# Phase-three pair gather on the Pool queue: how each token tile's row indices reach the indirect DMAs

A Trainium2 kernel in raw Bass, reviewed for correctness before it was run.

## The reference

~~~python
import numpy as np
import jax
import jax.numpy as jnp
def _softmax(x, axis=-1):
    return jax.nn.softmax(x, axis=axis)
def _gelu(x):
    return jax.nn.gelu(x, approximate=True)
def _silu(x):
    return jax.nn.silu(x)
def _sigmoid(x):
    return jax.nn.sigmoid(x)
def _layernorm(x, axis=-1, eps=1e-05):
    m = jnp.mean(x, axis=axis, keepdims=True)
    v = jnp.var(x, axis=axis, keepdims=True)
    return (x - m) / jnp.sqrt(v + eps)
def _scatter_add(tgt, idx, src, axis=0):
    return tgt.at[idx].add(src)
def _segment_sum(src, seg, n):
    return jax.ops.segment_sum(src, seg, n)
kernel_name = 'mk_lm_tower_d1_tok_ids1024_r4_c5c45f'
def setup_inputs(seed: int=0):
    np.random.seed(seed)
    _w = jnp.asarray
    def _rec_inputs():
        import jax
        import jax.numpy as jnp
        _rk = jax.random.key(seed)
        x = jax.random.randint(jax.random.fold_in(_rk, 1), (64, 128), 0, 12500, jnp.int32)
        return x
    x = _rec_inputs()
    def _L0_tok_setup():
        import jax, jax.numpy as jnp
        import numpy as np
        VOCAB = 12500
        EMBED_DIM = 256
        HALF = EMBED_DIM // 2
        BATCH, SEQ = (32, 512)
        key = jax.random.key(seed)
        ks = jax.random.split(key, 7)
        token_ids = jax.random.randint(ks[0], (BATCH, SEQ), 0, VOCAB)
        token_table = jax.random.normal(ks[1], (VOCAB, HALF), dtype=jnp.float32)
        op_table = jax.random.normal(ks[2], (10, HALF), dtype=jnp.float32)
        var_table = jax.random.normal(ks[3], (10, HALF), dtype=jnp.float32)
        const_table = jax.random.normal(ks[4], (10, HALF), dtype=jnp.float32)
        struct_table = jax.random.normal(ks[5], (10, HALF), dtype=jnp.float32)
        special_table = jax.random.normal(ks[6], (VOCAB - 40, HALF), dtype=jnp.float32)
        return {'token_ids': token_ids, 'token_table': token_table, 'op_table': op_table, 'var_table': var_table, 'const_table': const_table, 'struct_table': struct_table, 'special_table': special_table}
    _L0_tok_all = _L0_tok_setup()
    _L0_tok_in = {k: v for k, v in _L0_tok_all.items() if k in ('token_table', 'op_table', 'var_table', 'const_table', 'struct_table', 'special_table')}
    del _L0_tok_all
    def _L0_attn_setup():
        import jax, jax.numpy as jnp
        import numpy as np
        B, S, E, H = (4, 1024, 256, 16)
        D = E // H
        def _phi(x):
            return jax.nn.elu(x) + 1.0
        key = jax.random.key(seed)
        k1, k2, k3 = jax.random.split(key, 3)
        x = jax.random.normal(k1, (B, S, E), dtype=jnp.float32)
        W_qkv = jax.random.normal(k2, (E, 3 * E), dtype=jnp.float32) * E ** (-0.5)
        b_qkv = jnp.zeros((3 * E,), dtype=jnp.float32)
        W_proj = jax.random.normal(k3, (E, E), dtype=jnp.float32) * E ** (-0.5)
        b_proj = jnp.zeros((E,), dtype=jnp.float32)
        return {'x': x, 'W_qkv': W_qkv, 'b_qkv': b_qkv, 'W_proj': W_proj, 'b_proj': b_proj}
    _L0_attn_all = _L0_attn_setup()
    _L0_attn_in = {k: v for k, v in _L0_attn_all.items() if k in ('W_qkv', 'b_qkv', 'W_proj', 'b_proj')}
    del _L0_attn_all
    def _L0_ffn_setup():
        import jax, jax.numpy as jnp
        import numpy as np
        import math
        HID, HD, E, MIN_E = (256, 128, 16, 2)
        B, T = (4, 512)
        IS_CAUSAL = True
        def _l2norm(x, axis):
            return x / jnp.sqrt(jnp.sum(x * x, axis=axis, keepdims=True) + 1e-12)
        def _gating(hidden_states, sim_matrix, gates):
            b, t, c = hidden_states.shape
            flat = hidden_states.reshape(b * t, c)
            logits = _l2norm(flat, -1) @ _l2norm(sim_matrix, 0) - jax.nn.sigmoid(gates)
            gated = jax.nn.relu(logits)
            mask = (gated > 0).astype(gated.dtype)
            inactive = jnp.sum(mask, axis=1) == 0
            _, top_idx = jax.lax.top_k(logits, MIN_E)
            fb = jnp.sum(jax.nn.one_hot(top_idx, E, dtype=mask.dtype), axis=1)
            mask = mask + inactive[:, None].astype(mask.dtype) * fb
            masked = jnp.where(mask > 0, gated, -jnp.inf)
            probs = jax.nn.softmax(masked, axis=-1)
            return probs
        key = jax.random.key(seed)
        ks = jax.random.split(key, 6)
        a_qkv = math.sqrt(6.0 / (HID + HD))
        a_o = math.sqrt(6.0 / (HD + HID))
        return {'hidden_states': jax.random.normal(ks[0], (B, T, HID), jnp.float32), 'sim_matrix': jax.random.normal(ks[1], (HID, E), jnp.float32), 'gates': jnp.zeros((E,), jnp.float32), 'q_proj': jax.random.uniform(ks[2], (E, HID, HD), jnp.float32, -a_qkv, a_qkv), 'k_proj': jax.random.uniform(ks[3], (E, HID, HD), jnp.float32, -a_qkv, a_qkv), 'v_proj': jax.random.uniform(ks[4], (E, HID, HD), jnp.float32, -a_qkv, a_qkv), 'o_proj': jax.random.uniform(ks[5], (E, HD, HID), jnp.float32, -a_o, a_o)}
    _L0_ffn_all = _L0_ffn_setup()
    _L0_ffn_in = {k: v for k, v in _L0_ffn_all.items() if k in ('sim_matrix', 'gates', 'q_proj', 'k_proj', 'v_proj', 'o_proj')}
    del _L0_ffn_all
    return {'x': x, 'L0_tok_token_table': _L0_tok_in['token_table'], 'L0_tok_op_table': _L0_tok_in['op_table'], 'L0_tok_var_table': _L0_tok_in['var_table'], 'L0_tok_const_table': _L0_tok_in['const_table'], 'L0_tok_struct_table': _L0_tok_in['struct_table'], 'L0_tok_special_table': _L0_tok_in['special_table'], 'L0_attn_W_qkv': _L0_attn_in['W_qkv'], 'L0_attn_b_qkv': _L0_attn_in['b_qkv'], 'L0_attn_W_proj': _L0_attn_in['W_proj'], 'L0_attn_b_proj': _L0_attn_in['b_proj'], 'L0_ffn_sim_matrix': _L0_ffn_in['sim_matrix'], 'L0_ffn_gates': _L0_ffn_in['gates'], 'L0_ffn_q_proj': _L0_ffn_in['q_proj'], 'L0_ffn_k_proj': _L0_ffn_in['k_proj'], 'L0_ffn_v_proj': _L0_ffn_in['v_proj'], 'L0_ffn_o_proj': _L0_ffn_in['o_proj']}
def reference(x, L0_tok_token_table, L0_tok_op_table, L0_tok_var_table, L0_tok_const_table, L0_tok_struct_table, L0_tok_special_table, L0_attn_W_qkv, L0_attn_b_qkv, L0_attn_W_proj, L0_attn_b_proj, L0_ffn_sim_matrix, L0_ffn_gates, L0_ffn_q_proj, L0_ffn_k_proj, L0_ffn_v_proj, L0_ffn_o_proj):
    import jax
    import jax.numpy as jnp
    def _L0_tok_ref(token_ids, token_table, op_table, var_table, const_table, struct_table, special_table):
        import jax, jax.numpy as jnp
        import numpy as np
        VOCAB = 12500
        EMBED_DIM = 256
        HALF = EMBED_DIM // 2
        BATCH, SEQ = (32, 512)
        token_embeds = token_table[token_ids]
        cat_table = jnp.concatenate([op_table, var_table, const_table, struct_table, special_table], axis=0)
        category_embeds = cat_table[token_ids]
        return jnp.concatenate([token_embeds, category_embeds], axis=-1)
    def _L0_attn_ref(x, W_qkv, b_qkv, W_proj, b_proj):
        import jax, jax.numpy as jnp
        import numpy as np
        B, S, E, H = (4, 1024, 256, 16)
        D = E // H
        def _phi(x):
            return jax.nn.elu(x) + 1.0
        b, s, _ = x.shape
        qkv = (x @ W_qkv + b_qkv).reshape(b, s, 3, H, D)
        q, k, v = (qkv[:, :, 0], qkv[:, :, 1], qkv[:, :, 2])
        pq, pk = (_phi(q), _phi(k))
        kv = jnp.einsum('bshd,bshm->bhmd', pk, v)
        z = 1.0 / (jnp.einsum('bshd,bhd->bsh', pq, pk.sum(axis=1)) + 1e-06)
        attn = jnp.einsum('bshd,bhmd,bsh->bshm', pq, kv, z)
        attn = attn.reshape(b, s, H * D)
        _proj = attn @ W_proj + b_proj
        return attn
    def _L0_ffn_ref(hidden_states, sim_matrix, gates, q_proj, k_proj, v_proj, o_proj):
        import jax, jax.numpy as jnp
        import numpy as np
        import math
        HID, HD, E, MIN_E = (256, 128, 16, 2)
        B, T = (4, 512)
        IS_CAUSAL = True
        def _l2norm(x, axis):
            return x / jnp.sqrt(jnp.sum(x * x, axis=axis, keepdims=True) + 1e-12)
        def _gating(hidden_states, sim_matrix, gates):
            b, t, c = hidden_states.shape
            flat = hidden_states.reshape(b * t, c)
            logits = _l2norm(flat, -1) @ _l2norm(sim_matrix, 0) - jax.nn.sigmoid(gates)
            gated = jax.nn.relu(logits)
            mask = (gated > 0).astype(gated.dtype)
            inactive = jnp.sum(mask, axis=1) == 0
            _, top_idx = jax.lax.top_k(logits, MIN_E)
            fb = jnp.sum(jax.nn.one_hot(top_idx, E, dtype=mask.dtype), axis=1)
            mask = mask + inactive[:, None].astype(mask.dtype) * fb
            masked = jnp.where(mask > 0, gated, -jnp.inf)
            probs = jax.nn.softmax(masked, axis=-1)
            return probs
        b, t, c = hidden_states.shape
        rw = _gating(hidden_states, sim_matrix, gates).reshape(b, t, E)
        q = jnp.einsum('btc,ech,bte->bth', hidden_states, q_proj, rw)
        k = jnp.einsum('btc,ech,bte->bth', hidden_states, k_proj, rw)
        v = jnp.einsum('btc,ech,bte->bth', hidden_states, v_proj, rw)
        scale = 1.0 / math.sqrt(HD)
        scores = jnp.einsum('bqh,bkh->bqk', q, k) * scale
        if IS_CAUSAL:
            causal = jnp.tril(jnp.ones((t, t), dtype=bool))
            scores = jnp.where(causal[None], scores, -jnp.inf)
        attn = jax.nn.softmax(scores, axis=-1)
        ao = jnp.einsum('bqk,bkh->bqh', attn, v)
        out = jnp.einsum('bth,ehc,bte->btc', ao, o_proj, rw)
        return out
    h = _L0_tok_ref(x, L0_tok_token_table, L0_tok_op_table, L0_tok_var_table, L0_tok_const_table, L0_tok_struct_table, L0_tok_special_table)
    h = h + _L0_attn_ref(_layernorm(h, axis=-1), L0_attn_W_qkv, L0_attn_b_qkv, L0_attn_W_proj, L0_attn_b_proj)
    h = h + _L0_ffn_ref(_layernorm(h, axis=-1), L0_ffn_sim_matrix, L0_ffn_gates, L0_ffn_q_proj, L0_ffn_k_proj, L0_ffn_v_proj, L0_ffn_o_proj)
    return h
_drawn_inputs = setup_inputs
def setup_inputs(seed=0):
    import zlib
    import numpy as np
    out = dict(_drawn_inputs(seed))
    spreads = {'L0_attn_b_qkv': (0.0, 0.1), 'L0_attn_b_proj': (0.0, 0.1), 'L0_ffn_gates': (0.0, 0.1)}
    factors = {'L0_tok_op_table': 3.738,
     'L0_tok_var_table': 4.105,
     'L0_tok_const_table': 2.805,
     'L0_tok_struct_table': 3.463}
    for name, (base, spread) in spreads.items():
        noise = np.random.default_rng([zlib.crc32(name.encode()), seed]).standard_normal(out[name].shape)
        drawn = base * np.exp(spread * noise) if base else spread * noise
        out[name] = jnp.asarray(drawn.astype(out[name].dtype))
    for name, factor in factors.items():
        out[name] = (out[name] * factor).astype(out[name].dtype)
    return out
~~~

## The kernel before

This version passed the check below.

Parts that the change does not touch are left out, as marked.

~~~python
from contextlib import ExitStack
import concourse.bass as bass
from concourse import mybir
F32 = mybir.dt.float32
F32R = mybir.dt.float32r
I32 = mybir.dt.int32
U32 = mybir.dt.uint32
ALU = mybir.AluOpType
ACT = mybir.ActivationFunctionType
AX_X = mybir.AxisListType.X
P = 128
LN_EPS = 1e-5
NORM_EPS = 1e-12
DEN_EPS = 1e-6
MASKED = -1.0e30
P1_STEPS = ["ln1_stats", "ln1_moments", "ln2_stats", "ln2_moments", "roots_in", "roots", "centers", "x1_normed", "x1_turned", "x1_T", "x1_lo", "qk_product", "v_product", "qk_negative", "qk_exp", "v_copied",
            "phi", "phi_q_turned", "kv_product", "phi_q_T", "kv_masked", "attn_sums", "attn_den", "attn_z",
            "attn", "h2", "x2_normed", "x2_turned", "x2_T", "logits_product"]
GATE_STEPS = ["gate_scaled", "earlier_rows", "rank_product", "ranks", "position_index"]
P2_STEPS = ["pair_turned", "pair_hi", "pair_lo", "pair_product", "pair_copied"]
DENSE_STEPS = ["dense_stats", "dense_moments", "dense_eps", "dense_root", "dense_x2", "dense_turned", "dense_hi",
               "dense_lo"]
P3_STEPS = ["pair_picked", "first_row", "qkv_sum", "heads_turned", "heads_T", "scores",
            "scores_masked", "scores_negmax", "probs", "probs_rsum", "o_weights", "probs_turned", "probs_T", "ao_product",
            "aoT_hi", "aoT_lo", "v_sum", "out_sum"]
class Tile:
    def __init__(self, c, j=None, turns=None):
        self.c, self.j = c, j
        self.p, self.q = c % 2, c % 4
        self.t = c if j is None else j * 4 + c
        self.half = c // 2 if j is None else j * 2 + c // 2
        self.quarter = c // 4 if j is None else j + c // 4
        self.turns, self.eighth = turns, None
        if turns is not None or j is None:
            self.eighth = c // 8 if j is None else turns + c // 8
    def shift(self, k):
        return Tile(self.c + k, self.j, self.turns)
    @property
    def exists(self):
        return self.j is not None or self.c >= 0
    def inside(self, n):
        return self.j is not None or 0 <= self.c < n
def run(eng, step, first, last, low, high, turn=4):
    for c in range(first, low):
        step(Tile(c))
    with eng.Fori(0, (high + 1 - low) // turn) as j:
        for k in range(turn):
            step(Tile(low + k, j) if turn == 4 else Tile(low + k, j * 2, j))
    for c in range(high + 1, last + 1):
        step(Tile(c))
def build(nc, x_turned, embed, W_qkv, b_qkv, W_proj, b_proj, sim_matrix, gates, q_proj, k_proj, v_proj, o_proj, out):
    T, B = x_turned.shape
    C = embed.shape[1]
    CH = C // P
    E = gates.shape[0]
    HD = q_proj.shape[2]
    Y = 3 * HD
    D = 16
    HG = P // D
    G = C // P
    KVW = P + 2
    NUMW = P + HG
    HALF_SCALE = float(HD) ** -0.25
    REGION = (B + 1) * T
    PAIR_TILES = 2 * B + E
    WEIGHTS_FROM, DUMMIES_FROM = 7, 20
    QUAD = 4
    GROUPS = [(t, QUAD) for t in range(0, B - 8, QUAD)] + [(t, 2) for t in range(B - 8, B, 2)]
    N_ROOTS = B + 3
    N_X2, N_RAW = 10, 4
    LAST_STEP = B + 3
    TAIL_STEP = B - 3
    EARLY_TOKENS = B // 2
    EARLY = 2 * EARLY_TOKENS - E
    EARLY_Y = 6
    N_X = 11
    KEPT, LATE = 4, 16
    LATE_FROM = PAIR_TILES - LATE
    LATE_Y = LATE_FROM - 8
    SEGS = 2 * E + 1
    BIAS_LOW = 32
    OSLOT = E // 2
    POOL_SLOTS = (0, 3, 6)
    DVE_SLOTS = [s for s in range(OSLOT) if s not in POOL_SLOTS]
    N_POOLED = 2 * len(POOL_SLOTS) - 2
    assert T == P and HD == P and C == 2 * P and E == 16 and B == 4 * E and PAIR_TILES % 8 == 0
    assert EARLY <= 2 * EARLY_TOKENS - (E - 1) and EARLY % 24 == 0 and PAIR_TILES - EARLY <= P
    assert 2 * B - EARLY - KEPT * E >= LATE and (LATE_Y - EARLY) % 8 == 0 and KEPT == 4
    sorted_x = nc.dram_tensor("sorted_x", [E * REGION + E * P, C], F32, kind="Internal").ap()
    sorted_y = nc.dram_tensor("sorted_y", [PAIR_TILES * P, Y], F32, kind="Internal").ap()
    h2_rows = nc.dram_tensor("h2_rows", [B, T, C], F32, kind="Internal").ap()
    with ExitStack() as ctx:
        def sb(name, shape, dt=F32):
            return ctx.enter_context(nc.sbuf_tensor(name, shape, dt))
        def sem(name):
            return ctx.enter_context(nc.semaphore(name))
        def sems(name, n):
            return [sem(f"{name}{i}") for i in range(n)]
        ident = sb("ident", [P, P])
        x1T = sb("x1T", [P, C])
        causal, earlier = x1T[:, 0:P], x1T[:, P:2 * P]
        head_mask = sb("head_mask", [P, P])
        head_of_row = sb("head_of_row", [P, HG])
        ones = sb("ones", [P, P])
        ones_r = sb("ones_r", [P, P], F32R)
        earlier_r = sb("earlier_r", [P, P], F32R)
        ident_r = sb("ident_r", [P, P], F32R)
        causal_r = sb("causal_r", [P, P], F32R)
        zeros = sb("zeros", [P, C])
        minus_half = sb("minus_half", [P, E])
        eps = sb("eps", [P, 3])
        expert_no = sb("expert_no", [P, E])
        region_start = sb("region_start", [P, E])
# ... lines 114 to 118 left out
        gate_tmp = sb("gate_tmp", [P, E])
        ids = sb("ids", [P, B], U32)
        w_attn = sb("w_attn", [P, CH, 3 * C])
        wq = [sb(f"wq_{n}", [P, E, CH, Y], F32R) for n in ("hi", "lo")]
# ... lines 123 to 126 left out
        sim_inv = sb("sim_inv", [P, E])
        simn = sb("simn", [P, CH, E])
        h4 = sb("h4", [P, 4, C])
        h2 = [sb(f"h2_{p}", [P, C]) for p in range(2)]
        stats = sb("stats", [P, 4, 6])
        moments = sb("moments", [P, N_ROOTS, 2, 2])
        roots_in = sb("roots_in", [P, N_ROOTS, 3])
        roots = sb("roots", [P, N_ROOTS, 3])
        centers = sb("centers", [P, N_ROOTS, 2])
        x1 = sb("x1", [P, C])
        x2T = sb("x2T", [P, C])
        qk_neg = sb("qk_neg", [P, 2 * C])
        qk_e = sb("qk_e", [P, 2 * C])
        phi = sb("phi", [P, 2 * C])
        vx = sb("vx", [P, G, KVW])
        pqT = sb("pqT", [P, G, P])
        kvm = sb("kvm", [P, G, NUMW])
        den = sb("den", [P, G, HG])
        zden = sb("zden", [P, G, HG])
        attn = sb("attn", [P, C])
        scaled = sb("scaled", [P, QUAD, E])
        top_both = sb("top_both", [P, 2 * B * 8])
        top, top_at = [t.rearrange("p (b n) -> p b n", n=8) for t in (
            top_both[:, 0:B * 8], top_both[:, B * 8:2 * B * 8].bitcast(U32))]
        energy = sb("energy", [P, QUAD])
        is_one = sb("is_one", [P, QUAD, E])
        is_two = sb("is_two", [P, QUAD, E])
        top_two = sb("top_two", [P, QUAD, E], F32R)
        before_rows = sb("before_rows", [P, QUAD + 1, E], F32R)
        picked = sb("picked", [P, 2, QUAD, E])
        ranks = sb("ranks", [P, QUAD, E])
        next_row = sb("next_row", [P, E])
        counts = sb("counts", [P, E])
        third_max = sb("third_max", [P, 1])
        position_u = sb("position_u", [P, B, 2], U32)
        routing = sb("routing", [P, B, E])
        bias_raw = routing[:, :, :].rearrange("p b e -> p (b e)")[:, 0:3 * C]
        pair_w = sb("pair_w", [P, B, 2])
        pair_in_x = sb("pair_in_x", [P, B, 2])
        pair_at = sb("pair_at", [P, B, 2], U32)
        tab = sb("tab", [P, 2])
        tab_early = sb("tab_early", [P, 2])
        tiles_i = sb("tiles_i", [P, E], I32)
        tiles_f = sb("tiles_f", [P, E])
        tiles_cum = sb("tiles_cum", [P, E])
        before = sb("before", [P, E])
        used = sb("used", [P, E + 1])
        used_step = sb("used_step", [P, E])
        keep = sb("keep", [P, E])
        start = sb("start", [P, SEGS])
        later_start, late_start = start[:, 0:E], start[:, E + 1:SEGS]
        full = sb("full", [P, 2, E])
        n_full = sb("n_full", [P, 2])
        spare, late_cum = gate_tmp, sim_norm
        segs = sb("segs", [P, SEGS])
        segs_cum = sb("segs_cum", [P, SEGS])
        segs_before = sb("segs_before", [P, SEGS])
        offset = sb("offset", [P, SEGS])
        passed = sb("passed", [P, SEGS - 1])
        weight = sb("weight", [P, 2, SEGS - 1])
        weighted = picked[:, :, :, :].rearrange("p n t e -> p (n t e)")[:, 0:2 * (SEGS - 1)].rearrange(
            "p (n j) -> p n j", n=2)
        y_shift = sb("y_shift", [P, E, 3])
        y_step = sb("y_step", [P, 3 * E - 1])
        tab_tmp = sb("tab_tmp", [P, 4])
        tab_i = sb("tab_i", [1, 2, P], I32)
        early_i = sb("early_i", [1, 2, EARLY], I32)
        fill_i = sb("fill_i", [1, E // 2], I32)
        fill_at = sb("fill_at", [P, E // 2], U32)
        flag_f = sb("flag_f", [1, 1])
        flag_i = sb("flag_i", [1, 1], I32)
        row_x = sb("row_x", [P, 4, C])
        row_y = sb("row_y", [P, 4, Y])
        split = [[sb(f"split_{n}{q}", [P, CH, P], F32R) for n in ("hi", "lo")] for q in range(4)]
        raw_all = sb("raw", [P, N_RAW * C])
        raw = [raw_all[:, n * C:(n + 1) * C] for n in range(N_RAW)]
        y_flat = row_y[:, :, :].rearrange("p q y -> p (q y)")
        x2 = [y_flat[:, n * C:(n + 1) * C] for n in range(4 * Y // C)]
        x2_more = sb("x2_more", [P, (N_X2 - len(x2)) * C])
        x2 += [x2_more[:, n * C:(n + 1) * C] for n in range(N_X2 - len(x2))]
        h = [h4[:, q, :] for q in range(4)] + [row_x[:, q, :] for q in range(4)]
        x_buf = [h4[:, q, :] for q in range(4)] + [b[:, c * C:(c + 1) * C] for b in (phi, qk_neg, qk_e) for c in range(2)]
        x_buf += [x1[:, :]]
        y_buf = row_y, w_attn[:, :, :].rearrange("p c n -> p (c n)").rearrange("p (q y) -> p q y", y=Y)
        y_pair = [b[:, q:q + 2, :] for b in y_buf for q in (0, 2)]
        y_pair_raw = raw_all[:, 0:2 * Y].rearrange("p (q y) -> p q y", y=Y)
        y_pair_early = y_pair[2:4] + [y_pair_raw]
        y_pair_late = [y_pair_raw] + [b.rearrange("p (q y) -> p q y", y=Y) for b in (
            top_both[:, 0:2 * Y], x2_more[:, 0:2 * Y])]
        qkv = [w_attn[:, :, :].rearrange("p c n -> p (c n)")[:, q * Y:(q + 1) * Y] for q in range(4)]
        pair_now = [sb(f"pair_now{q}", [P, 2], U32) for q in range(4)]
        w_attn_s = [w[:, :, :].rearrange("p e c -> p (e c)")[:, 0:CH * 3 * C].rearrange("p (c n) -> p c n", c=CH)
                    for w in wo]
        x1T_s = [w[:, :, :].rearrange("p c t -> p (c t)") for w in split[0]]
        headsT = x1T[:, :].rearrange("p (a t) -> p a t", a=2)
        pr = attn[:, P:2 * P]
        score = attn[:, 0:P]
        prT = pqT[:, 0, :]
        acc_v = [[x1, x2[-1]], [qk_e[:, 0:C], qk_e[:, C:2 * C]]]
        acc_p = [x2T, qk_neg[:, 0:C]]
        wide = [b.rearrange("p (b e) -> p b e", e=E) for b in (
            h4[:, :, :].rearrange("p q c -> p (q c)"), row_x[:, :, :].rearrange("p q c -> p (q c)"),
            y_flat[:, 0:B * E], w_attn[:, :, :].rearrange("p c n -> p (c n)")[:, 0:B * E])]
        gates_shifted = wide[0]
        top_two_f = moments[:, :, :, :].rearrange("p r n m -> p (r n m)")[:, 0:2 * B].rearrange("p (b n) -> p b n", n=2)
        gap, gates_open = [centers[:, :, :].rearrange("p r n -> p (r n)")[:, n * B:(n + 1) * B] for n in range(2)]
        sneg = sb("sneg", [P, 1])
        psumm = sb("psumm", [P, 2])
        rwo = [sb(f"rwo{p}", [P, E]) for p in range(2)]
        o_part = [h4[:, 0:2, :], h4[:, 2:4, :],
                  phi[:, :].rearrange("p (j c) -> p j c", j=2)]
        aoT = [[w[:, 0, :] for w in split[p]] for p in range(2)]
        banks = [ctx.enter_context(nc.psum_tensor(f"bank{b}", [P, 512], F32)) for b in range(8)]
        ps_x1, ps_qk, ps_v, ps_pq, ps_kvb, ps_sumb, ps_x2, ps_gate = banks
        ps_kv = ps_kvb[:, 0:G * KVW].rearrange("p (g n) -> p g n", g=G)
        ps_sums = ps_sumb[:, 0:G * NUMW].rearrange("p (g n) -> p g n", g=G)
        ps_logits = [ps_gate[:, n * QUAD * E:(n + 1) * QUAD * E].rearrange("p (t e) -> p t e", e=E) for n in range(2)]
        ps_rank = ps_sumb[:, G * NUMW:G * NUMW + QUAD * E].rearrange("p (t e) -> p t e", e=E)
        ps_count = ps_sumb[:, G * NUMW + QUAD * E:G * NUMW + QUAD * E + E]
        ps_early = ps_sumb[0:1, G * NUMW + QUAD * E + E:G * NUMW + QUAD * E + E + 2 * EARLY]
        ps_tables = ps_x2[0:1, 0:3 * P]
        ps_turn, ps_y, ps_dense = banks[0:2], banks[2:5], banks[2:6]
        ps_o = banks[0:6]
        ps_heads, ps_score = banks[6][:, 0:2 * P], banks[6][:, 2 * P:3 * P]
        ps_prob, ps_ao = banks[7][:, 0:P], banks[7][:, P:2 * P]
        done = {s: sem(s) for s in P1_STEPS + GATE_STEPS + P2_STEPS + DENSE_STEPS + P3_STEPS}
        rows_gathered = sems("rows_gathered", 4)
        scattered = sems("scattered", N_X2)
        h2_stored = sems("h2_stored", 2)
        raw_loaded = sems("raw_loaded", N_RAW)
        weights_hi = sem("weights_hi")
        weights_lo = sem("weights_lo")
        weights_v = sem("weights_v")
        weights_a = sem("weights_a")
        routed = sem("routed")
        routed_v = sem("routed_v")
        bias_cleared = sem("bias_cleared")
        ids_loaded = sem("ids_loaded")
        inputs_loaded = sem("inputs_loaded")
        attn_loaded = sem("attn_loaded")
        dummies_zeroed = sem("dummies_zeroed")
        ident_ready = sem("ident_ready")
        moments_set = sem("moments_set")
        consts_base = sem("consts_base")
        consts_ready = sem("consts_ready")
        setup_v = sem("setup_v")
        setup_own = sem("setup_own")
        setup_p = sem("setup_p")
        setup_a = sem("setup_a")
        setup_t = sem("setup_t")
        table_v = sem("table_v")
        gate_own = sem("gate_own")
        table_t = sem("table_t")
        tables_ready = sem("tables_ready")
        fill_ready = sem("fill_ready")
        fill_own = sem("fill_own")
        regions_filled = sem("regions_filled")
        others_filled = sem("others_filled")
        pair_loaded = sems("pair_loaded", N_X)
        y_stored = sems("y_stored", 4)
        y_stored_late = sems("y_stored_late", 3)
        y_stored_early = sems("y_stored_early", EARLY_Y // 2)
        early_v = sem("early_v")
        early_ready = sem("early_ready")
        y_ready = sem("y_ready")
        dense_loaded = sem("dense_loaded")
        dense_product = sem("dense_product")
        dense_added = sem("dense_added")
        dense_stored = sem("dense_stored")
        pairs_placed = sem("pairs_placed")
        y_filled = sem("y_filled")
        pairs_gathered = sems("pairs_gathered", 2)
        h2_loaded = sems("h2_loaded", 2)
        stored = sems("stored", 2)
        o_product = sem("o_product")
        o_scaled = sem("o_scaled")
        o_pooled = sem("o_pooled")
        o_added = sem("o_added")
        N_CONSTS = 20
        EARLY_GROUP = EARLY_TOKENS // QUAD - 1
        N_EARLY_OPS, N_EARLY_TAB = 15, 9
# ... lines 308 to 457 left out
        def _(sp):
# ... lines 459 to 478 left out
            def load_pair(tile):
# ... lines 480 to 486 left out
                after(sp, "pair_turned", tile.shift(-N_X))
                sp.dma_start(x_buf[tile.c % N_X], sorted_x[bass.ds(rows[tile.q], P), :]
                             ).then_inc(pair_loaded[tile.c % N_X], 16)
            def store_pair(first):
# ... lines 491 to 513 left out
            for c in range(EARLY):
# ... lines 515 to 517 left out
                if 20 <= c < 20 + E and c % 2:
                    sp.dma_start(sorted_x[bass.ds(fills[(c - 20) // 2], P), :], zeros[:, :]
                                 ).then_inc(regions_filled, 16)
                if c + N_X < EARLY:
# ... lines 522 to 554 left out
            def dense_way():
# ... lines 556 to 564 left out
                def token_tile(t, first):
# ... lines 566 to 568 left out
                    sp.wait_ge(dense_added, t * E + E)
                    sp.dma_start(sorted_y[bass.ds(t * T, T), :], row_y[:, 0, :]).then_inc(dense_stored, 16)
                every_tile(sp, token_tile)
                sp.wait_ge(dense_stored, 16 * B)
# ... lines 573 to 588 left out
        def _(pool):
            def offsets(index):
                return bass.IndirectOffsetOnAxis(ap=index, axis=0)
            def gather_rows(tile):
                if tile.inside(B):
                    pool.indirect_dma_start(out=h[tile.c % 8], out_offset=None, in_=embed,
                                            in_offset=offsets(ids[:, tile.c:tile.c + 1])
                                            ).then_inc(rows_gathered[tile.q], 16)
            pool.memset(bias_raw, 0.0).then_inc(bias_cleared, 1)
# ... lines 598 to 641 left out
                               pattern=[[D, HG], [0, D]], channel_multiplier=-1).then_inc(consts_ready, 1)
            pool.affine_select(out=head_of_row[:, :], in_=head_of_row[:, :], compare_op=ALU.is_ge, fill=0.0,
                               base=D - 1, pattern=[[D, HG]], channel_multiplier=-1).then_inc(consts_ready, 1)
            pool.wait_ge(consts_ready, N_CONSTS)
            waits_taken = [0]
            def take_wait():
                n = waits_taken[0] % 8
                waits_taken[0] += 1
                pool.tensor_tensor(waiter[:, n:n + 1], ones[:, 0:1], ones[:, 0:1], ALU.add)
            first_gathers = {-5: (1,), -4: (2,), -3: (3, 4)}
            def step1(i):
                row = i.c + 4
                if 0 <= row < N_ROOTS:
                    pool.wait_ge(done["roots_in"], row + 1)
                    pool.tensor_tensor(roots[:, row, :], roots_in[:, row, :], minus_half[:, 0:3], ALU.pow
                                       ).then_inc(done["roots"], 1)
                if i.c == -1:
                    pool.wait_ge(setup_v, 4)
                    pool.tensor_tensor(sim_inv[:, :], sim_norm[:, :], minus_half[:, :], ALU.pow
                                       ).then_inc(setup_p, 1)
                for t in first_gathers.get(i.c, (i.c + 7,) if i.c >= -2 else ()):
                    gather_rows(Tile(t))
                for t, n in scatters_at(i.c):
                    quad_done(pool, "position_index", group_of(t))
                    pool.indirect_dma_start(out=sorted_x, out_offset=offsets(position_u[:, t, n:n + 1]),
                                            in_=x2[t % N_X2], in_offset=None
                                            ).then_inc(scattered[t % N_X2], 16)
            run1(pool, step1, LAST_STEP)
            pool.wait_ge(fill_ready, 2)
            for e in range(E // 2):
                pool.indirect_dma_start(out=sorted_x, out_offset=offsets(fill_at[:, e:e + 1]), in_=zeros[:, :],
                                        in_offset=None).then_inc(others_filled, 16)
            def sorted_way():
                rows = pair_in_x[:, :, :].rearrange("p b n -> p (b n)")
                term, total = [pqT[:, g, :] for g in range(2)], kvm[:, 0, 0:2 * B]
                count = 0
                limits = (region_start[:, :], later_start, late_start)
                for n in range(3 * E - 1):
                    e, part = (n + 1) // 3, (n + 1) % 3
                    if n > 1:
                        pool.wait_ge(pairs_placed, count - 1)
                    limit = limits[part][:, e:e + 1]
                    pool.tensor_scalar(term[n % 2], rows, limit, y_step[:, n:n + 1],
                                       ALU.is_ge, ALU.mult).then_inc(pairs_placed, 1)
                    pool.wait_ge(pairs_placed, count + 1)
                    pool.tensor_tensor(total, total if n else rows, term[n % 2], ALU.add
                                       ).then_inc(pairs_placed, 1)
                    count += 2
                pool.wait_ge(pairs_placed, count)
                pool.tensor_copy(pair_at[:, :, :].rearrange("p b n -> p (b n)"), total).then_inc(pairs_placed, 1)
                pool.wait_ge(pairs_placed, count + 1)
                middle_stored(pool)
                for c in range(-4, 0):
                    step3(Tile(c))
            def dense_way():
                def token_tile(t, first):
                    pool.wait_ge(done["dense_moments"], t + 1)
                    pool.tensor_tensor(roots_in[:, 0, 0:1], moments[:, 0, 0, 1:2], eps[:, 0:1], ALU.add
                                       ).then_inc(done["dense_eps"], 1)
                    pool.wait_ge(done["dense_eps"], t + 1)
                    pool.tensor_tensor(roots[:, 0, 0:1], roots_in[:, 0, 0:1], minus_half[:, 0:1], ALU.pow
                                       ).then_inc(done["dense_root"], 1)
                every_tile(pool, token_tile)
                pool.memset(pair_w[:, :, 0], 1.0).then_inc(pairs_placed, 1)
                pool.memset(pair_w[:, :, 1], 0.0).then_inc(pairs_placed, 1)
                for n in range(2):
                    pool.iota(pair_at[:, :, n], pattern=[[T, B]], base=0, channel_multiplier=1,
                              allow_small_or_imprecise_dtypes=True).then_inc(pairs_placed, 1)
                pool.wait_ge(pairs_placed, 4)
                pool.wait_ge(y_ready, 1)
                for c in range(-4, 0):
                    step3(Tile(c))
            def add_part(tile, s):
                k = POOL_SLOTS.index(s)
                part, acc = o_part[k], acc_p[tile.p]
                if k == 0:
                    return
                scaled_done(pool, tile, s)
                if k == 1:
                    after(pool, "out_sum", tile.shift(-2))
                    pool.tensor_tensor(acc[:, :], part[:, 0, :], o_part[0][:, 1, :], ALU.add).then_inc(o_pooled, 1)
                    pool.wait_ge(o_pooled, tile.t * N_POOLED + 1)
                else:
                    pool.wait_ge(o_pooled, tile.t * N_POOLED + 2 * k - 2)
                    pool.tensor_tensor(acc[:, :], part[:, 0, :], acc[:, :], ALU.add).then_inc(o_pooled, 1)
                    pool.wait_ge(o_pooled, tile.t * N_POOLED + 2 * k - 1)
                pool.tensor_tensor(acc[:, :], part[:, 1, :], acc[:, :], ALU.add).then_inc(o_pooled, 1)
            def step3(i):
                tile = i.shift(4)
                if tile.inside(B):
                    pool.tensor_copy(pair_now[tile.q][:, :],
                                     pair_at[:, bass.ds(tile.t, 1), :].rearrange("p o n -> p (o n)")
                                     ).then_inc(done["pair_picked"], 1)
                    after(pool, "pair_picked", tile)
                    after(pool, "qkv_sum", tile.shift(-2))
                    take_wait()
                    for n in range(2):
                        pool.indirect_dma_start(out=row_y[:, 2 * tile.p + n, :], out_offset=None,
                                                in_=sorted_y[0:LATE_FROM * P, :] if tile.c < KEPT else sorted_y,
                                                in_offset=offsets(pair_now[tile.q][:, n:n + 1])
                                                ).then_inc(pairs_gathered[tile.p], 16)
                if i.inside(B):
                    for s in POOL_SLOTS:
                        add_part(i, s)
            branch(pool, sorted_way, dense_way)
            pool.wait_ge(y_ready, 1)
            run3(pool, step3)
        @block.scalar
        def _(act):
            act.dma_start(w_attn[:, :, :], W_qkv.rearrange("(c p) n -> p c n", p=P)).then_inc(attn_loaded, 16)
            act.wait_ge(inputs_loaded, 64)
            act.activation(gate_bias[:, :], gate_tmp[:, :], ACT.Exp, scale=-1.0).then_inc(setup_a, 1)
            act.copy(bias[:, :], bias_raw).then_inc(setup_a, 1)
            act.wait_ge(attn_loaded, 16)
            act.copy(w_attn_s[0], w_attn[:, :, :]).then_inc(setup_a, 1)
            act.wait_ge(consts_ready, N_CONSTS)
            act.copy(earlier_r[:, :], earlier)
            act.copy(ident_r[:, :], ident[:, :])
            act.copy(causal_r[:, :], causal)
            act.copy(ones_r[:, :], ones[:, :]).then_inc(setup_a, 1)
            def second_norm(tile):
                t = tile.c
                scatter_done(act, t - N_X2)
                after(act, "centers", tile.shift(3))
                act.activation(x2[t % N_X2], h2[tile.p][:, :], ACT.Identity, scale=roots[:, t + 3, 1:2],
                               bias=centers[:, t + 3, 1:2]).then_inc(done["x2_normed"], 1)
            def second_turned(tile):
                after(act, "x2_turned", tile)
                after(act, "logits_product", tile.shift(-1))
                act.copy(x2T[:, :], ps_x2[:, 0:C]).then_inc(done["x2_T"], 1)
            def split_and_copy(i):
                tile = i.shift(2)
                if tile.inside(PAIR_TILES):
                    after(act, "pair_product", tile.shift(-4))
                    after(act, "pair_turned", tile)
                    act.copy(split[tile.q][0][:, :, :].rearrange("p c t -> p (c t)"),
                             ps_turn[tile.p][:, 0:C]).then_inc(done["pair_hi"], 1)
                if i.inside(PAIR_TILES) and i.p:
                    if i.c < EARLY_Y:
                        act.wait_ge(weights_lo, 3 * E)
                    y_landed(act, i)
                    after(act, "pair_copied", i.shift(-1))
                    after(act, "pair_product", i)
                    pair, m = y_slot(i)
                    act.copy(pair[:, m, :], ps_y[i.c % len(ps_y)][:, 0:Y]).then_inc(done["pair_copied"], 1)
            def step1(i):
                tile = i.shift(3)
                if tile.inside(B):
                    after(act, "qk_product", tile)
                    act.activation(qk_neg[:, :], ps_qk[:, :], ACT.Relu, scale=-1.0
                                   ).then_inc(done["qk_negative"], 1)
                    after(act, "qk_negative", tile)
                    after(act, "phi", tile.shift(-1))
                    act.activation(qk_e[:, :], qk_neg[:, :], ACT.Exp, scale=-1.0).then_inc(done["qk_exp"], 1)
                tile = i.shift(4)
                if tile.inside(B):
                    t = tile.c
                    after(act, "x1_turned", tile.shift(-1))
                    after(act, "centers", tile)
                    act.activation(x1[:, :], h[t % 8], ACT.Identity, scale=roots[:, t, 0:1],
                                   bias=centers[:, t, 0:1]).then_inc(done["x1_normed"], 1)
                if i.shift(1).inside(B):
                    second_norm(i.shift(1))
                tile = i.shift(3)
                if tile.inside(B):
                    after(act, "v_product", tile)
                    after(act, "kv_product", tile.shift(-1))
                    act.copy(vx[:, :, 0:P], ps_v[:, 0:C].rearrange("p (g n) -> p g n", g=G)
                             ).then_inc(done["v_copied"], 1)
                if i.c == TAIL_STEP - 1:
                    split_and_copy(Tile(-2))
                tile = i.shift(4)
                if tile.inside(B):
                    after(act, "x1_turned", tile)
                    after(act, "v_product", tile.shift(-1))
                    act.copy(x1T_s[0], ps_x1[:, 0:C]).then_inc(done["x1_T"], 1)
                tile = i.shift(3)
                if tile.inside(B):
                    after(act, "phi_q_turned", tile)
                    after(act, "attn_sums", tile.shift(-1))
                    act.copy(pqT[:, :, :].rearrange("p g t -> p (g t)"), ps_pq[:, 0:C]
                             ).then_inc(done["phi_q_T"], 1)
                if i.shift(1).inside(B):
                    second_turned(i.shift(1))
                for n in weights_at(i.c):
                    weight_hi(act, n)
            run1(act, step1)
            split_and_copy(Tile(-1))
            def tail(k):
                if k == 5:
# ... lines 832 to 879 left out
            def heads_copied(tile):
                after(act, "heads_turned", tile)
                act.mul(headsT[:, :, :].rearrange("p a t -> p (a t)"), ps_heads, HALF_SCALE
                        ).then_inc(done["heads_T"], 1)
            def first_rows(tile):
                landed_half(act, pairs_gathered, tile, dmas=2)
                act.mul(qkv[tile.q][:, :], row_y[:, 2 * tile.p, :],
                        pair_w[:, bass.ds(tile.t, 1), 0:1].rearrange("p o n -> p (o n)")
                        ).then_inc(done["first_row"], 1)
            def ao_high(tile):
                product_done(act, tile.shift(-2), OSLOT - 1)
# ... lines 891 to 893 left out
                after(act, "probs_rsum", tile)
                act.mul(rwo[tile.p][:, :], routing[:, bass.ds(tile.t, 1), :].rearrange("p o e -> p (o e)"),
                        psumm[:, 1:2]).then_inc(done["o_weights"], 1)
            def lead_in(k):
# ... lines 898 to 932 left out
        def _(dve):
# ... lines 934 to 1263 left out
            N_FINAL_OPS = 26
# ... lines 1265 to 1361 left out
            def dense_way():
# ... lines 1363 to 1393 left out
                def token_tile(t, first):
                    now = routing[:, bass.ds(t, 1), :].rearrange("p o e -> p (o e)")
                    if not first:
                        dve.wait_ge(dense_stored, t * 16)
# ... lines 1398 to 1448 left out
            def scores_limited(tile):
                after(dve, "probs", tile.shift(-1))
                after(dve, "scores", tile)
                dve.tensor_tensor(score, ps_score, causal_r[:, :].bitcast(F32), ALU.add
                                  ).then_inc(done["scores_masked"], 1)
# ... lines 1454 to 1456 left out
            def second_rows(tile):
                after(dve, "first_row", tile)
                dve.scalar_tensor_tensor(qkv[tile.q][:, :], row_y[:, 2 * tile.p + 1, :],
                                         pair_w[:, bass.ds(tile.t, 1), 1:2].rearrange("p o n -> p (o n)"),
                                         qkv[tile.q][:, :], ALU.mult, ALU.add).then_inc(done["qkv_sum"], 1)
            def lead_in(k):
                if k == 136:
# ... lines 1464 to 1510 left out
        def _(pe):
# ... lines 1512 to 1620 left out
            def turn_and_product(i):
# ... lines 1622 to 1633 left out
                if i.inside(PAIR_TILES):
# ... lines 1635 to 1639 left out
                    product(ps_y[i.c % len(ps_y)][:, 0:Y], [[w[:, c, :] for c in range(CH)] for w in split[i.q]],
                            [[w[:, bass.ds(e, 1), c, :].rearrange("p e n -> p (e n)") for c in range(CH)]
                             for w in wq]).then_inc(done["pair_product"], 1)
            def tail(k):
# ... lines 1644 to 1711 left out
            def heads_turn(tile):
                after(pe, "scores_masked", tile.shift(-1))
                after(pe, "heads_T", tile.shift(-1))
                after(pe, "qkv_sum", tile)
                turn(ps_heads, *halves(qkv[tile.q])).then_inc(done["heads_turned"], 1)
            def ao_product(tile):
                after(pe, "aoT_lo", tile.shift(-1))
# ... lines 1719 to 1721 left out
            def scores_product(tile):
                after(pe, "heads_T", tile)
                pe.matmul(ps_score, headsT[:, 0, :], headsT[:, 1, :], start=True, stop=True
                          ).then_inc(done["scores"], 1)
            def lead_in(k):
                if k == 137:
# ... lines 1728 to 1755 left out
_TABLES = ["L0_tok_op_table", "L0_tok_var_table", "L0_tok_const_table", "L0_tok_struct_table",
           "L0_tok_special_table"]
_INS = ["x_turned", "embed_table", "L0_attn_W_qkv", "L0_attn_b_qkv", "L0_attn_W_proj",
        "L0_attn_b_proj", "L0_ffn_sim_matrix", "L0_ffn_gates", "L0_ffn_q_proj", "L0_ffn_k_proj",
        "L0_ffn_v_proj", "L0_ffn_o_proj"]
def kernel(**inputs):
# ... lines 1762 to 1771 left out
    for name in _INS:
        a = _np.ascontiguousarray(laid_out[name])
        arrays[f"in_{name}"] = a
        args.append(nc.dram_tensor(f"in_{name}", a.shape, _mybir.dt.from_np(a.dtype), kind="ExternalInput").ap())
    b, t = inputs["x"].shape
    c = 2 * inputs["L0_tok_token_table"].shape[1]
    args.append(nc.dram_tensor("out_h", (b, t, c), _mybir.dt.float32, kind="ExternalOutput").ap())
# ... lines 1779 to 1782 left out
~~~

## The change

Phase three gathers two rows of `sorted_y` per token into `row_y`, using row numbers held in `pair_at`. Before the change, Pool first copied each tile's two index columns into one of four `pair_now` buffers, signalled `pair_picked` and waited on it. The new version lets each indirect DMA take its index column directly from `pair_at`. This removes one Pool copy, one semaphore wait and four small buffers from every token tile.

~~~diff
--- before.py
+++ after.py
@@ -19,9 +19,9 @@
 GATE_STEPS = ["gate_scaled", "earlier_rows", "rank_product", "ranks", "position_index"]
 P2_STEPS = ["pair_turned", "pair_hi", "pair_lo", "pair_product", "pair_copied"]
 DENSE_STEPS = ["dense_stats", "dense_moments", "dense_eps", "dense_root", "dense_x2", "dense_turned", "dense_hi",
                "dense_lo"]
-P3_STEPS = ["pair_picked", "first_row", "qkv_sum", "heads_turned", "heads_T", "scores",
+P3_STEPS = ["first_row", "qkv_sum", "heads_turned", "heads_T", "scores",
             "scores_masked", "scores_negmax", "probs", "probs_rsum", "o_weights", "probs_turned", "probs_T", "ao_product",
             "aoT_hi", "aoT_lo", "v_sum", "out_sum"]
 class Tile:
     def __init__(self, c, j=None, turns=None):
@@ -213,9 +213,8 @@
         y_pair_early = y_pair[2:4] + [y_pair_raw]
         y_pair_late = [y_pair_raw] + [b.rearrange("p (q y) -> p q y", y=Y) for b in (
             top_both[:, 0:2 * Y], x2_more[:, 0:2 * Y])]
         qkv = [w_attn[:, :, :].rearrange("p c n -> p (c n)")[:, q * Y:(q + 1) * Y] for q in range(4)]
-        pair_now = [sb(f"pair_now{q}", [P, 2], U32) for q in range(4)]
         w_attn_s = [w[:, :, :].rearrange("p e c -> p (e c)")[:, 0:CH * 3 * C].rearrange("p (c n) -> p c n", c=CH)
                     for w in wo]
         x1T_s = [w[:, :, :].rearrange("p c t -> p (c t)") for w in split[0]]
         headsT = x1T[:, :].rearrange("p (a t) -> p a t", a=2)
@@ -728,18 +727,14 @@
                 pool.tensor_tensor(acc[:, :], part[:, 1, :], acc[:, :], ALU.add).then_inc(o_pooled, 1)
             def step3(i):
                 tile = i.shift(4)
                 if tile.inside(B):
-                    pool.tensor_copy(pair_now[tile.q][:, :],
-                                     pair_at[:, bass.ds(tile.t, 1), :].rearrange("p o n -> p (o n)")
-                                     ).then_inc(done["pair_picked"], 1)
-                    after(pool, "pair_picked", tile)
                     after(pool, "qkv_sum", tile.shift(-2))
                     take_wait()
                     for n in range(2):
                         pool.indirect_dma_start(out=row_y[:, 2 * tile.p + n, :], out_offset=None,
                                                 in_=sorted_y[0:LATE_FROM * P, :] if tile.c < KEPT else sorted_y,
-                                                in_offset=offsets(pair_now[tile.q][:, n:n + 1])
+                                                in_offset=offsets(pair_at[:, tile.t, n:n + 1])
                                                 ).then_inc(pairs_gathered[tile.p], 16)
                 if i.inside(B):
                     for s in POOL_SLOTS:
                         add_part(i, s)
~~~

## The check

The check is the build for the chip, then a run in the instruction-level simulator with its race detector on. The run must end, and the outputs must be finite and agree with the reference within bounds. The ways it can end:

A. it passes
B. a data race: two accesses to the same memory (SBUF, PSUM or DRAM) that nothing orders, a PSUM bank conflict among them
C. a semaphore race: a wait that different increments can meet, or an increment or clear that is not ordered with a wait and can change what the wait sees
D. deadlock or hang: instructions wait on each other for ever, whether the build finds the cycle, the simulator stops, or the run times out
E. NaN or inf turns up in an output or on the way
F. wrong values: finite, but they differ from the reference by more than the check allows
G. a read of memory that was never written or still holds another tile's data, or an access out of bounds
H. the build refuses the kernel: no space, an operand or instruction that the hardware rules do not allow, or a check of the builder such as low-precision accumulation
I. the chip stops the program with an error

## The review, before the run

**What moved.** `step3` now issues both gathers with `in_offset=offsets(pair_at[:, tile.t, n:n+1])`. The `pair_now` buffers, the `pair_picked` semaphore, its copy and its wait are gone. Every `pair_picked` and `pair_now` use visible in the old text is removed. A use in an elided part would raise a Python error, but both names appear only in Pool's own code.

**Order on `pair_at`.**
- On the sorted path, the last writer is `pool.tensor_copy(pair_at..., total).then_inc(pairs_placed, 1)`. `pool.wait_ge(pairs_placed, count + 1)` follows before any `step3`. With 47 trips at two increments each, `count` is 94, so the wait is for 95, which is every increment made.
- On the dense path, two memsets and two iotas make four increments, and `pool.wait_ge(pairs_placed, 4)` covers them.
- Nothing shown writes `pair_at` later, so a gather in flight cannot see its indices overwritten. The four rotating buffers were not needed for that purpose. Safe.

**Order on `row_y`.**
- Tile t uses slots `2 * tile.p + n`, so a slot returns after two tiles.
- `after(pool, "qkv_sum", tile.shift(-2))` remains. `qkv_sum` follows `first_row`, so both readers of the old slot have finished. `take_wait()` is also unchanged.

**Counts on `pairs_gathered`.** There are still two DMAs of 16 on `pairs_gathered[tile.p]`, which is 32 per tile of one parity. `landed_half(..., dmas=2)` matches. The next pair on that semaphore is issued only after `qkv_sum(t-2)`, so increments of different tiles do not mix.

**Order on `sorted_y`.** `middle_stored(pool)` comes before the lead-in, which reads only `sorted_y[0:LATE_FROM * P, :]`. `pool.wait_ge(y_ready, 1)` comes before the loop. Both are unchanged.

**Static trips.** The lead-in calls `step3(Tile(c))` for c = -4..-1. The shifted tiles have `tile.t` = 0..3, which are Python integers. `pair_at[:, 0, n:n+1]` then has the same [P, 1] form as `position_u[:, t, n:n+1]`, which already works as an index operand. Dtype U32 is right, and the bound t < 64 holds.

**Loop trips: the doubtful place.** Inside `eng.Fori`, `Tile.__init__` sets `self.t` to `j * 4 + c`, an expression over a loop register. If `run3` passes such tiles, the index operand's start is 2 * (4j + c) + n elements into the `pair_at` row, known only at run time. Two separate things must then hold.

1. *The subscript.* `tile.t` is used as a bare subscript. Every other run-time index on a middle axis that is visible goes through `bass.ds(..., 1)` and a rearrange. Examples are `routing[:, bass.ds(t, 1), :]` and `w[:, bass.ds(e, 1), c, :]`. No visible line indexes an axis with a bare loop expression. If only integers and slices are taken there, construction stops.

2. *The offset operand.* For such tiles, even in `ds` form, the index list of an indirect DMA would sit at a register-held address. Every other visible indirect DMA has static offsets: `ids[:, tile.c:tile.c + 1]`, `position_u[:, t, n:n + 1]` and `fill_at[:, e:e + 1]`. The old code paid for a copy and a semaphore round trip on each tile, and these gathers took a fixed address. A compute copy can take a run-time source. No shown line establishes that an offset operand can.

If the builder accepted the operand but kept only its static part, later trips would reuse early tiles' indices. The rows would be valid and finite but belong to the wrong tokens, giving wrong values rather than a race or NaN. If registers are honoured, the result equals the old one, since numerics and counts are untouched.

**Least trust:** `offsets(pair_at[:, tile.t, n:n + 1])` in the looped trips of `step3`.

Deadlock looks unlikely because the removed wait and its increment were both on Pool and left together. PSUM is not touched.

Chances: A 29%, B 2%, C 1%, D 2%, E 1%, F 13%, G 4%, H 46%, I 2%.

Forecast: H.

## The result

The version failed with a data race.

~~~text
RaceCondition: Single-core race (core 0)
WRITE(waiter) without proper synchronization with prior op WRITE(waiter) which is Pool instruction #400, but this WRITE is only synchronized with Pool instructions through #399.
Prior Instruction I-3365 :  PL TensorTensor wait:S[y_stored_late2]>=16 out=[dt.float32@waiter_set:[[8, 128], [1, 1]]] in=[dt.float32@ones_set:[[128, 128], [1, 1]], dt.float32@ones_set:[[128, 128], [1, 1]]] op=AluOpType.add 
Current Instruction I-3452 :  PL TensorTensor wait:S[qkv_sum]>=3 out=[dt.float32@waiter_set:[[8, 128], [1, 1]]] in=[dt.float32@ones_set:[[128, 128], [1, 1]], dt.float32@ones_set:[[128, 128], [1, 1]]] op=AluOpType.add 
~~~

## The repair

A later version passed the same check. Against the failing version:

~~~diff
--- before.py
+++ after.py
@@ -723,19 +723,18 @@
                 else:
                     pool.wait_ge(o_pooled, tile.t * N_POOLED + 2 * k - 2)
                     pool.tensor_tensor(acc[:, :], part[:, 0, :], acc[:, :], ALU.add).then_inc(o_pooled, 1)
                     pool.wait_ge(o_pooled, tile.t * N_POOLED + 2 * k - 1)
                 pool.tensor_tensor(acc[:, :], part[:, 1, :], acc[:, :], ALU.add).then_inc(o_pooled, 1)
             def step3(i):
                 tile = i.shift(4)
                 if tile.inside(B):
                     after(pool, "qkv_sum", tile.shift(-2))
-                    take_wait()
                     for n in range(2):
                         pool.indirect_dma_start(out=row_y[:, 2 * tile.p + n, :], out_offset=None,
                                                 in_=sorted_y[0:LATE_FROM * P, :] if tile.c < KEPT else sorted_y,
                                                 in_offset=offsets(pair_at[:, tile.t, n:n + 1])
                                                 ).then_inc(pairs_gathered[tile.p], 16)
                 if i.inside(B):
                     for s in POOL_SLOTS:
                         add_part(i, s)
             branch(pool, sorted_way, dense_way)
~~~

## Why

**The fault.** `take_wait()` emits a real Pool instruction that writes memory: `pool.tensor_tensor(waiter[:, n:n + 1], ones[:, 0:1], ones[:, 0:1], ALU.add)`. It carries a wait, as the tool shows: both instructions named are adds of `ones` into `waiter`, each with a semaphore wait attached. The column comes from `waits_taken[0] % 8`, a Python counter that advances while the kernel is built. The write raises no semaphore, so nothing can wait for it directly.

In the old code each tile did three things in `step3`. It copied into `pair_now` with an increment of `pair_picked`, waited with `after(pool, "pair_picked", tile)`, and only later called `take_wait()`. That wait on Pool's own later instruction also ordered the Pool compute instructions issued before that copy, including earlier `waiter` writes. The change deleted it as if it protected only `pair_now`.

**The message.** The current write waits for `S[qkv_sum]>=3`. If `after` waits for the tile number plus one, as the pattern of the explicit waits suggests, `tile.shift(-2)` is tile 2 and this is tile 4, the step with `i.c` = 0. That is the first step after the lead-in `for c in range(-4, 0)`.

The prior write waits for `S[y_stored_late2]>=16`, which points to the sorted path. The best fit is tile 0's `take_wait()`. For tile 0, `tile.shift(-2)` does not exist, so no `qkv_sum` wait is expected there. A wait left pending by `middle_stored(pool)` would then land on that instruction.

The columns fit this reading. The sorted lead-in takes four columns, for tiles 0 to 3. The dense lead-in takes four more at build time, although it does not run here. Tile 4 is then eight calls after tile 0, and 8 % 8 brings back the same column.

Between the two writes no shown Pool wait covers the first. `pairs_placed` ends with the copy into `pair_at`, before the lead-in. `o_pooled` begins in `add_part`, which runs only after tile 4's gathers are issued. The `qkv_sum` wait shows that gathers landed and that ACT and DVE consumed them, but gathers do not prove that an earlier Pool add has finished. So the tool finds order only through Pool #399, while the earlier write is #400. On later steps the `o_pooled` waits in `add_part` would cover earlier `waiter` writes.

**The repair.** It deletes one line, `take_wait()`, from `step3`. The `after(pool, "qkv_sum", tile.shift(-2))` line stays, so the wait now precedes the first `indirect_dma_start` directly. That instruction writes `row_y`, not `waiter`. The later conflicting write no longer exists, so this is a cure and not a silencing of the check, and the protection of `row_y` remains.

The index line `offsets(pair_at[:, tile.t, n:n + 1])` is identical in the failing and the passing version. It has nothing to do with the fault, and it was accepted and gave right values.

**Not settled.** The bodies of `middle_stored`, `branch`, `after` and `run3` are left out, and the message prints no column offset. That #400 is tile 0's write, and that the dense arm's calls close the cycle of eight, are inferences from the counts. A wider rotation, or a semaphore on the `waiter` write with a wait for it before the column is reused, would probably also answer the tool; not run.

## On a chip

Harm is unlikely on the lines shown: both writes store the same sum of `ones` in the same bytes, and no shown line reads `waiter`. The Trainium skill's "GPSIMD Engine Reference" says each Q7 core serves its own 16 partitions and starts the next instruction when it finishes its share, so two writes to one column should also land in order within a core. No chip run is shown.

## The review in hindsight

The step that went wrong is "`take_wait()` is also unchanged." The text was unchanged, but what ordered it was not. The review did not ask what `take_wait()` writes and never listed `waiter` as a buffer, although the printed body is a `tensor_tensor` into `waiter[:, n:n + 1]` with no `then_inc`.

The same gap appears in "the removed wait and its increment were both on Pool and left together." This closes the deadlock question, but it does not ask which other accesses that wait had been ordering.

The shown code could raise the suspicion before any run. Columns repeat every eight calls, the two lead-ins make four calls each, and the `pair_picked` wait was the only visible Pool wait on its own work between the `pairs_placed` waits and the first `o_pooled` wait. B received 2%.

The line named for least trust, `offsets(pair_at[:, tile.t, n:n + 1])`, stands unchanged in the version that passed, so the H and F suspicions are refuted.

## What to carry to other kernels

When a same-engine semaphore round trip is removed, list every access it was ordering, not only the buffer it was named for. A dummy compute instruction that carries a wait, such as the add in `take_wait()`, writes memory too, so its scratch columns need an ordering on reuse. Count a rotating slot chosen by a Python counter as the build counts it, including calls in a branch arm that does not run. On Pool, program order alone did not satisfy the race detector for two writes to one place.
